# A change to a kernel

A Trainium2 kernel in raw Bass for eight cores. Each change is traced through the code before it is run; then its result is given, and at the end why.

## The inputs

From the reference program:

~~~python
kernel_name = 'mk_hybrid_d1_jaxref_r8_ad1b65'
~~~

The reference program's inputs, by name, type and shape, before any split over the cores:

~~~text
L0_attn_a_x: float32 [4, 1024, 128]
L0_attn_a_w_qkv: float32 [384, 128]
L0_attn_a_b_qkv: float32 [384]
L0_attn_a_w_o: float32 [128, 128]
L0_attn_a_b_o: float32 [128]
L0_attn_b_Wq: float32 [128, 128]
L0_attn_b_bq: float32 [128]
L0_attn_b_Wk: float32 [128, 128]
L0_attn_b_bk: float32 [128]
L0_attn_b_Wv: float32 [128, 128]
L0_attn_b_bv: float32 [128]
L0_attn_b_Wo: float32 [128, 128]
L0_attn_b_bo: float32 [128]
L0_ffn_Wg: float32 [8, 128]
L0_ffn_W1: float32 [8, 352, 128]
L0_ffn_W2: float32 [8, 352, 128]
L0_ffn_W3: float32 [8, 128, 352]
~~~

## The kernel

This version passes the check below. Parts that the changes do not touch are left out, as marked.

~~~python
from contextlib import ExitStack
import concourse.bass as bass
from concourse import mybir
F32 = mybir.dt.float32
F32R = mybir.dt.float32r
I32 = mybir.dt.int32
U32 = mybir.dt.uint32
ALU = mybir.AluOpType
ACT = mybir.ActivationFunctionType
AX_X = mybir.AxisListType.X
CORES = 8
P = 128
B, N, D = 4, 1024, 128
SHARE = CORES // B
OWN = N // SHARE
TILES, OWN_TILES = N // P, OWN // P
E, HID, TOP = 8, 352, 2
NA = 8
NB = 16
DB = D // NB
EPS = 1e-5
CT = 4
CHUNK = CT * P
HID_PARTS = -(-HID // P)
HID_PAD = HID_PARTS * P
ROUND = 1.5 * 2.0 ** 30
# ... lines 27 to 38 left out
SCALE = float(DB) ** -0.5
class Chip:
    def __init__(self, nc, ctx):
        self.nc, self.ctx = nc, ctx
    def sb(self, name, shape, dt=F32):
        return self.ctx.enter_context(self.nc.sbuf_tensor(name, shape, dt))
    def sem(self, name):
        return self.ctx.enter_context(self.nc.semaphore(name))
PACKS = {
# ... lines 48 to 59 left out
class Pack:
    def __init__(self, ctx, nc, name):
        self.name = name
        self.all = ctx.enter_context(nc.sbuf_tensor(name, [P, sum(size(shape) for _, shape in PACKS[name])], F32))
    def __getitem__(self, name):
        at = 0
# ... lines 66 to 75 left out
class Steps:
    def __init__(self, eng, sem):
        self.eng, self.sem, self.n = eng, sem, 0
    def did(self, ins):
        ins.then_inc(self.sem, 1)
        self.n += 1
        return self.n
    def wait(self, n):
        self.eng.wait_ge(self.sem, n)
class Stage:
    def __init__(self, nc, c, ctx, tag):
        self.nc, self.c, self.ctx, self.tag = nc, c, ctx, tag
    def sb(self, name, shape, dt=F32):
        return self.ctx.enter_context(self.nc.sbuf_tensor(f"{self.tag}_{name}", shape, dt))
    def psum(self, name, shape):
        return self.ctx.enter_context(self.nc.psum_tensor(f"{self.tag}_{name}", shape, F32))
    def sem(self, name):
        return self.c.sem(f"{self.tag}_{name}")
def keep_warm(nc, dst, src, count):
    for _ in range(count):
        nc.tensor.matmul(dst, src[:, 0:P], src, start=True, stop=True)
class Norm:
    def __init__(self, nc, c, tag, tiles, by_pool=False):
# ... lines 99 to 111 left out
    def variances(self, own, tiles):
        nc = self.nc
        own.wait(own.n)
        for t in tiles:
            done = own.did(nc.vector.bn_aggr(self.moments[:, t, :], self.stats[:, t, :]))
        own.wait(done)
        at = slice(tiles[0], tiles[-1] + 1)
        nc.vector.tensor_scalar(self.std[:, at], self.moments[:, at, 1], EPS, None, ALU.add).then_inc(self.var_ready, 1)
    def root_by_pool(self, pool, tiles, count):
        at = slice(tiles[0], tiles[-1] + 1)
        pool.wait_ge(self.var_ready, count)
        self.nc.gpsimd.tensor_tensor(self.std[:, at], self.std[:, at], self.c.minus_half[:, at], ALU.pow).then_inc(self.std_ready, 1)
    def root(self, act, tiles, count):
        at = slice(tiles[0], tiles[-1] + 1)
        act.wait_ge(self.var_ready, count)
        self.nc.scalar.activation(self.std[:, at], self.std[:, at], ACT.Sqrt).then_inc(self.std_ready, 1)
    def invert(self, dve, own, tiles, count):
        at = slice(tiles[0], tiles[-1] + 1)
# ... lines 130 to 132 left out
        own.wait(own.did(self.nc.vector.reciprocal(self.std[:, at], self.std[:, at])))
    def invert_for_scalar(self, dve, own, tiles, count, ready):
        at = slice(tiles[0], tiles[-1] + 1)
        self.invert(dve, own, tiles, count)
        self.nc.vector.scalar_tensor_tensor(out=self.shift[:, at], in0=self.moments[:, at, 0], scalar=-1.0, in1=self.std[:, at],
                                            op0=ALU.mult, op1=ALU.mult).then_inc(ready, 1)
    def apply_by_scalar(self, dst, t):
        return self.nc.scalar.activation(dst, self.c.x[:, t, :], ACT.Identity, bias=self.shift[:, t:t + 1],
                                         scale=self.std[:, t:t + 1])
# ... lines 142 to 144 left out
class Padded:
    BY_VECTOR, BY_SCALAR = (0, 1), (2, 3)
    def __init__(self, nc, c, ctx):
        self.nc, self.c = nc, c
        def sb(name, shape, dt=F32):
            return ctx.enter_context(nc.sbuf_tensor(name, shape, dt))
# ... lines 151 to 153 left out
    def zero(self, done):
        for hid in self.hid:
            self.nc.gpsimd.memset(hid[:, HID:], 0.0).then_inc(done, 1)
    def zero_by_scalar(self, done):
        one = self.c.ident[:, 0:1]
        for pads in self.k_pad:
            for pad in pads:
                self.nc.scalar.activation(pad[:], one.broadcast_to([P, N]), ACT.Copy, scale=0.0).then_inc(done, 1)
        for t in range(TILES):
            rows = self.v_all[:, t].rearrange("p h r -> p (h r)")
            self.nc.scalar.activation(rows, one.broadcast_to([P, NB * STRIP]), ACT.Copy, scale=0.0).then_inc(done, 1)
def attention_a(nc, c, io, padded, norm, next_norm):
    HALVES = ((0, CT), (CT, TILES))
    W_CHUNKS = 2
    with ExitStack() as ctx:
# ... lines 169 to 172 left out
        xn = s.sb("xn", [P, TILES, D])
        xnt = s.sb("xnt", [P, N])
# ... lines 175 to 184 left out
        p_y = [s.psum(f"p_y{u}", [P, CT, D]) for u in range(2)]
# ... lines 186 to 192 left out
        xnt_ready = s.sem("xnt_ready")
# ... lines 194 to 202 left out
        y_ready = s.sem("y_ready")
# ... lines 204 to 215 left out
        def _(sp):
            sp.dma_start(c.x[:, 0:CT, :], io["x"][:, 0:CT, :]).then_inc(x_in[0], 16)
            sp.dma_start(first_in.all[:], io["pack_first"]).then_inc(first_here, 16)
            sp.dma_start(c.x[:, CT:, :], io["x"][:, CT:, :]).then_inc(x_in[1], 16)
            sp.dma_start(fold_in.all[:], io["pack_fold"]).then_inc(fold_here, 16)
            sp.dma_start(c.pack_r.all[:], io["pack_r"]).then_inc(routing_here, 16)
            for n in range(W_CHUNKS):
                sp.dma_start(c.w_in[:, w_chunk(n)], io["w_in"][:, w_chunk(n)]).then_inc(w_here[n], 16)
            for e in range(0, E, E // 2):
                at = slice(e, e + E // 2)
                sp.dma_start(c.w_out[:, at], io["w_out"][:, at]).then_inc(later_in, 16)
            sp.dma_start(c.pack_b.all[:], io["pack_b"]).then_inc(later_in, 16)
            sp.wait_ge(first_here, 16)
            sp.dma_start(c.x_rows[0:1, :], c.ident[0:1, 0:D]).then_inc(later_in, 16)
# ... lines 230 to 232 left out
        def _(pool):
# ... lines 234 to 236 left out
            for tiles, codes in c.token_codes.items():
                for t in range(tiles):
                    nc.gpsimd.tensor_scalar(codes[:, t * P:(t + 1) * P], c.pack_r["minus_iota"], -float(tiles), float(t + 1),
                                            ALU.mult, ALU.add).then_inc(zeroed, 1)
        @block.scalar
        def _(act):
# ... lines 243 to 246 left out
            for u, (lo, hi) in enumerate(HALVES):
                act.wait_ge(xt_ready, u + 1)
                nc.scalar.activation(xnt[:, lo * P:hi * P], p_t[u][:], ACT.Copy).then_inc(xnt_ready, 1)
            act.wait_ge(vkwo_ready, 1)
            nc.scalar.activation(vk_wo[:], p_fold[:, 1], ACT.Copy).then_inc(vkwo_copied, 1)
            act.wait_ge(fold_ready, 1)
            nc.scalar.activation(fold[:], p_fold[:, 2], ACT.Copy).then_inc(fold_copied, 1)
            for n in range(W_CHUNKS):
                at = w_chunk(n)
                act.wait_ge(w_here[n], 16)
                nc.scalar.activation(c.w_high[:, at], c.w_in[:, at], ACT.Copy).then_inc(w_high, 1)
# ... lines 258 to 263 left out
        def _(dve):
# ... lines 265 to 275 left out
            for n in range(TILES):
# ... lines 277 to 279 left out
                nc.vector.tensor_tensor(kv[n % 4][:], p_kv[n % 2][:, 0:2 * D], bkv, ALU.add).then_inc(kv_copied, 1)
            dve.wait_ge(fold_here, 16)
            dve.wait_ge(vk_ready, TILES)
            nc.vector.tensor_tensor(vk[:], p_fold[:, 0], mask, ALU.mult).then_inc(vk_masked, 1)
            dve.wait_ge(fold_copied, 1)
            nc.vector.tensor_tensor(bias[:], p_fold[:, 3], bo, ALU.add).then_inc(biased, 1)
# ... lines 286 to 289 left out
            for u, (lo, hi) in enumerate(HALVES):
                dve.wait_ge(y_ready, u + 1)
                own.wait(own.n)
                nc.vector.tensor_tensor(c.x[:, lo:hi, :], c.x[:, lo:hi, :], p_y[u][:], ALU.add).then_inc(x_done, 1)
# ... lines 294 to 298 left out
        def _(pe):
            def vk_of(n):
                pe.wait_ge(kv_copied, n + 1)
                nc.tensor.matmul(p_fold[:, 0], kv[n % 4][:, D:2 * D], kv[n % 4][:, 0:D],
                                 start=n == 0, stop=n == TILES - 1).then_inc(vk_ready, 1)
# ... lines 304 to 311 left out
            for n in range(TILES):
                pe.wait_ge(xnt_ready, n // CT + 1)
# ... lines 314 to 322 left out
            nc.tensor.matmul(p_fold[:, 1], vk[:], wo, start=True, stop=True).then_inc(vkwo_ready, 1)
            pe.wait_ge(vkwo_copied, 1)
            nc.tensor.matmul(p_fold[:, 2], wq, vk_wo[:], start=True, stop=True)
            nc.tensor.matmul(p_fold[:, 3], bq, vk_wo[:], start=True, stop=True).then_inc(fold_ready, 1)
            pe.wait_ge(fold_copied, 1)
            for u, (lo, hi) in enumerate(HALVES):
                for t in range(lo, hi):
                    last = nc.tensor.matmul(p_y[u][:, t - lo, :], xnt[:, t * P:(t + 1) * P], fold[:], start=True, stop=True)
                last.then_inc(y_ready, 1)
            keep_warm(nc, p_t[0][:], xnt[:, 0:CHUNK], WARM_LAST)
def feed_forward(nc, c, padded, tag, T, norm, next_norm=None, out=None):
    S = slots(T)
    ROWS = TOP * T * P
# ... lines 336 to 352 stand in the diff
        first = T == TILES
# ... lines 354 to 360 stand in the diff
        onehot = s.sb("onehot", [P, T, TOP, E])
        chosen = s.sb("chosen", [P, E, PITCH], F32R)
# ... lines 363 to 395 stand in the diff
        p_xnt, p_score, p_rank, p_table = bank[0:2], bank[2:4], bank[4], bank[5]
        p_weight = bank[6]
        p_gate, p_up, p_turn, p_y = bank[0:2], bank[2:4], bank[4], bank[5][:, 0:D]
        p_sum = [bank[6 + u][:, 0:SUM_COLS] for u in range(SUMS)]
        p_back = bank[0:2]
        own_step = sem("own_step")
        xn_ready = sem("xn_ready")
        xnt_ready = sem("xnt_ready")
        xnt_copied = sem("xnt_copied")
        scores_ready = sem("scores_ready")
        consts_ready = sem("consts_ready")
        chosen_ready = sem("chosen_ready")
        rank_ready = sem("rank_ready")
# ... lines 409 to 415 stand in the diff
        silu_done = sem("silu_done")
# ... lines 417 to 422 stand in the diff
            pads_zeroed = sem("pads_zeroed")
            w_low = sem("w_low")
        x_low = sem("x_low")
        weights_ready = sem("weights_ready")
        weight_table_ready = sem("weight_table_ready")
        weight_at_ready = sem("weight_at_ready")
        high_done = sem("high_done")
        low_done = sem("low_done")
        spread_done = sem("spread_done")
        summed = sem("summed")
# ... lines 433 to 440 stand in the diff
        def turned_at(j):
            return j + XT_LEAD + 1
        def sum_half(u):
            first = u * HALF * P
            return p_sum[first // SUM_COLS][:, first % SUM_COLS:first % SUM_COLS + HALF * P]
        block = ctx.enter_context(nc.Block())
        @block.sync
        def _(sp):
            for u, (lo, hi) in enumerate(HALVES):
                if u:
                    sp.wait_ge(xn_ready, HALF)
                sp.dma_start(x_table[:, lo:hi], c.xn[:, lo:hi, :]).then_inc(x_stored, 16)
            if out is not None:
                for u, (lo, hi) in enumerate(HALVES):
                    sp.wait_ge(x_added, u + 1)
                    sp.dma_start(out[:, lo:hi, :], c.x[:, lo:hi, :]).then_inc(stored, 16)
                sp.wait_ge(stored, 32)
        @block.gpsimd
        def _(pool):
            def gather(j):
                nc.gpsimd.indirect_dma_start(x_slot[:, j, :], None, x_rows,
                                             bass.IndirectOffsetOnAxis(ap=x_index[:, j:j + 1].bitcast(U32), axis=0)).then_inc(gathered[j % len(gathered)], 16)
            pool.wait_ge(x_stored, 32)
# ... lines 464 to 474 stand in the diff
            nc.scalar.activation(ones[:], c.pack_r["ones"], ACT.Copy).then_inc(consts_ready, 1)
            for u, (lo, hi) in enumerate(HALVES):
                act.wait_ge(xnt_ready, u + 1)
                nc.scalar.activation(xnt[:, lo * P:hi * P], p_xnt[u][:, 0:HALF * P], ACT.Copy).then_inc(xnt_copied, 1)
# ... lines 479 to 502 stand in the diff
                for u, (lo, hi) in enumerate(HALVES):
                    next_norm.root(act, range(lo, hi), u + 1)
                    if u == 0:
                        for t in range(lo, hi):
                            if t == lo:
                                act.wait_ge(next_shifted, 1)
                            next_norm.apply_by_scalar(c.xn[:, t, :], t)
        @block.vector
        def _(dve):
            own = Steps(dve, own_step)
            def then(ins):
                own.wait(own.did(ins))
# ... lines 515 to 522 stand in the diff
            own.did(nc.vector.memset(keep[:, :, 0:1], 0.0))
            norm.invert(dve, own, range(HALF, T), 2)
            for t in range(HALF, T):
                norm.apply(c.xn[:, t, :], t).then_inc(xn_ready, 1)
            if first:
                split_weights(0)
            for u, (lo, hi) in enumerate(HALVES):
                score = p_score[u][:, 0:HALF * E].rearrange("p (t e) -> p t e", t=HALF)
                dve.wait_ge(scores_ready, u + 1)
                for t in range(lo, hi):
                    last = own.did(nc.vector.max(best[:, t, :], score[:, t - lo, :]))
                own.wait(last)
                for t in range(lo, hi):
                    own.did(nc.vector.max_index(best_at[:, t, :], best[:, t, :], score[:, t - lo, :]))
            own.wait(own.n)
            then(nc.vector.tensor_copy(best_atf[:], best_at[:, :, 0:TOP]))
            then(nc.vector.tensor_tensor(onehot[:], c.iota.unsqueeze(1).unsqueeze(1).broadcast_to([P, T, TOP, E]),
                                         best_atf[:].unsqueeze(3).broadcast_to([P, T, TOP, E]), ALU.is_equal))
            then(nc.vector.tensor_tensor(chosen[:, :, 1:T + 1].rearrange("p e t -> p t e"), onehot[:, :, 0, :], onehot[:, :, 1, :], ALU.add))
            nc.vector.tensor_tensor_scan(running[:].rearrange("p e t -> p (e t)"), keep[:].rearrange("p e t -> p (e t)"),
                                         chosen[:].bitcast(F32).rearrange("p e t -> p (e t)"), 0.0, ALU.mult, ALU.add).then_inc(chosen_ready, 1)
            weights = best[:, :, 0:TOP]
            high, low = (weight_parts[:, n, :].rearrange("p (t k) -> p t k", k=TOP) for n in range(2))
            then(nc.vector.tensor_copy(high, weights))
            own.did(nc.vector.tensor_tensor(low, weights, high.bitcast(F32), ALU.subtract))
            if first:
# ... lines 549 to 618 stand in the diff
                nc.vector.tensor_tensor(c.x[:, lo:hi, :], c.x[:, lo:hi, :], p_back[u][:, 0:HALF * P].rearrange("p (t d) -> p t d", d=D),
                                        ALU.add).then_inc(x_added, 1)
                if next_norm is not None:
                    if u:
                        next_norm.invert_for_scalar(dve, own, range(0, HALF), 1, next_shifted)
                    dve.wait_ge(x_added, u + 1)
                    next_norm.statistics(own, range(lo, hi))
        @block.tensor
        def _(pe):
            for u, (lo, hi) in enumerate(HALVES):
                for t in range(lo, hi):
                    if u:
                        pe.wait_ge(xn_ready, t - lo + 1)
                    last = nc.tensor.transpose(p_xnt[u][:, (t - lo) * P:(t - lo + 1) * P], c.xn[:, t, :], c.ident)
                last.then_inc(xnt_ready, 1)
            for u, (lo, hi) in enumerate(HALVES):
                pe.wait_ge(xnt_copied, u + 1)
                for t in range(lo, hi):
# ... lines 637 to 668 stand in the diff
                    for m, (x_part, w_part) in enumerate(((0, 0), (0, 1), (1, 0))):
                        for n, bank_of in enumerate((p_gate, p_up)):
                            last = nc.tensor.matmul(bank_of[j % 2][:, 0:HID], x_parts[j % 3][:, x_part, :],
                                                    w_parts[w_part][:, bass.ds(experts[j], 1), n, :].rearrange("p a h -> p (a h)"),
# ... lines 673 to 680 stand in the diff
                        last = nc.tensor.transpose(p_turn[:, n * P:(n + 1) * P], hid[(j - HID_LAG) % HID_RING][:, n * P:(n + 1) * P], c.ident)
                if x:
                    nxt = j + XT_LEAD
                    pe.wait_ge(gathered[nxt % len(gathered)], 16 * (nxt // len(gathered) + 1))
                    last = nc.tensor.transpose(p_turn[:, HID_PAD:HID_PAD + P], x_slot[:, nxt, :], c.ident)
                if hidden or x:
# ... lines 687 to 709 stand in the diff
                for t in range(lo, hi):
                    last = nc.tensor.transpose(p_back[u][:, (t - lo) * P:(t - lo + 1) * P], y_sum[u][:, (t - lo) * P:(t - lo + 1) * P], c.ident)
                last.then_inc(back_ready, 1)
def softmax_attention(nc, c, tag, norm, next_norm, padded):
    UT = 2
    UQ = UT * P
    UNITS = GROUPS * OWN_TILES // UT
    HALF = N // 2
    PAIR = HALF // UQ
    PAIRS = TILES // PAIR
    SLOTS = GH * PAIRS
    LEAD = 7
# ... lines 722 to 736 left out
    with ExitStack() as ctx:
        s = Stage(nc, c, ctx, tag)
        sem = s.sem
        whole = [s.sb(f"whole{u}", [P, HALF]) for u in range(2)]
        xn = c.xn
        xnt = [s.sb(f"xnt{u}", [P, HALF]) for u in range(2)]
# ... lines 743 to 755 left out
        bank = [s.psum(f"bank{n}", [P, HALF]) for n in range(8)]
# ... lines 757 to 773 left out
        xnt_ready = sem("xnt_ready")
# ... lines 775 to 800 left out
        y_ready = sem("y_ready")
# ... lines 802 to 809 left out
        def late(step, slot, after=0):
# ... lines 811 to 830 left out
        def own_strip(h, half):
            at = slice(half * HALF, (half + 1) * HALF)
# ... lines 833 to 847 left out
        def _(pool):
# ... lines 849 to 851 left out
            for n in range(FIRST, len(PROJ)):
# ... lines 853 to 860 left out
                nc.gpsimd.tensor_tensor(stack_of(n), whole[n % 2][:], low[n % 2][:].bitcast(F32),
                                        ALU.subtract).then_inc(pool_stack_ready, 1)
                if n == len(PROJ) - 1:
                    own = c.x[:, 0:OWN_TILES, :]
                    pool.wait_ge(bias_copied, 1)
                    nc.gpsimd.tensor_tensor(own, own, bias[:].unsqueeze(1).broadcast_to([P, OWN_TILES, D]),
                                            ALU.add).then_inc(biased, 1)
# ... lines 868 to 870 left out
        def _(act):
            def copy_xt(u):
                act.wait_ge(xt_ready, u + 1)
                nc.scalar.activation(xnt[u][:], bank[3 + u][:], ACT.Copy).then_inc(xnt_ready, 1)
            def alone_of(half):
                act.wait_ge(stack_ready, 2 + half)
                for h in padded.BY_SCALAR:
                    dst, src = own_strip(h, half)
                    nc.scalar.activation(dst, src, ACT.Copy).then_inc(scalar_alone, 1)
            def low_of(n):
# ... lines 881 to 887 left out
                nc.scalar.activation(low[n % 2][:], proj_bank(n)[:], ACT.Identity, bias=low_bias, scale=low_rows).then_inc(low_ready, 1)
# ... lines 889 to 892 left out
            def copy_v(u):
                act.wait_ge(v_ready, u + 1)
                act.wait_ge(ones_ready, 1)
                nc.scalar.activation(v_all[:, u * CT:(u + 1) * CT, :, 0:DB],
                                     bank[3 + u][:].rearrange("p (t h d) -> p t h d", t=CT, h=NB), ACT.Copy).then_inc(v_copied, 1)
            def exp(n):
# ... lines 899 to 901 left out
                nc.scalar.activation(prob[n % (2 * GH)][:].rearrange("p a q -> p (a q)"), e_bank(n)[:], ACT.Exp,
                                     scale=SCALE).then_inc(exp_done, 1)
            def copy_o(n):
# ... lines 905 to 907 left out
                nc.scalar.activation(o_t[n % 2][:], p_o[:, 0:UQ], ACT.Copy).then_inc(o_copied, 1)
            def copy_nat_t(n, src):
                act.wait_ge(nat_t_ready, n + 1)
                nc.scalar.activation(o_nat_t[n][:], src[:, 0:UQ], ACT.Copy).then_inc(nat_t_copied, 1)
# ... lines 912 to 938 left out
        def _(dve):
# ... lines 940 to 954 left out
            def negate_max(u):
                rows = neg_max[u % 2]
# ... lines 957 to 961 left out
                nc.vector.scalar_tensor_tensor(out=rows[:, :, :, MAX_ROW + 1].bitcast(F32R), in0=unit_max[:], scalar=-1.0,
                                               in1=rows[:, :, :, MAX_ROW], op0=ALU.mult, op1=ALU.subtract).then_inc(m_ready, 1)
            def add_max(u):
                g, at = unit(u)
                dve.wait_ge(mt_ready, u + 1)
                queries = q_st[g][:, at:at + UQ]
                nc.vector.tensor_tensor(queries, p_m[:, 0:UQ], queries.bitcast(F32), ALU.add).then_inc(qm_ready, 1)
            def scale_output(u):
                g, at = unit(u)
# ... lines 971 to 975 left out
                nc.vector.tensor_tensor(dst, heads[:, :, :, 0:DB], inv_den[:].unsqueeze(3).broadcast_to([P, UT, GH, DB]),
                                        ALU.mult).then_inc(o_done, 1)
            def add_y(n, src):
                dve.wait_ge(y_ready, n + 1)
                tiles = range(n * UT, (n + 1) * UT)
                at = slice(tiles[0], tiles[-1] + 1)
                nc.vector.tensor_tensor(c.x[:, at, :], c.x[:, at, :], src[:, 0:UQ].rearrange("p (t d) -> p t d", t=UT),
                                        ALU.add).then_inc(x_added, 1)
# ... lines 984 to 999 left out
            nc.vector.tensor_tensor(bias[:], p_m[:, 0:D], c.pack_b["bo_b"], ALU.add).then_inc(bias_copied, 1)
# ... lines 1001 to 1019 left out
        def _(pe):
# ... lines 1021 to 1026 left out
            def project(n):
# ... lines 1028 to 1043 left out
                pe.wait_ge(xnt_ready, half + 1)
                nc.tensor.matmul(proj_bank(n)[:], w[:, g, :], xnt[half][:], start=True, stop=True).then_inc(proj_ready, 1)
            def values(u):
                pe.wait_ge(xnt_ready, u + 1)
# ... lines 1048 to 1054 left out
            def scores(n):
                u, t, h, half = tile_of(n)
                g, at = unit(u)
# ... lines 1058 to 1064 left out
                nc.tensor.matmul(p_s[n % RING][:], q_st[g][:, at + t * P:at + (t + 1) * P],
                                 k_pad[g % 2][h][:, half * HALF:(half + 1) * HALF], start=True, stop=True).then_inc(s_ready, 1)
# ... lines 1067 to 1075 left out
            def scores_t(n):
                u, i = n // SLOTS, n % SLOTS
                g, at = unit(u)
# ... lines 1079 to 1101 left out
            def transpose_output(u):
# ... lines 1103 to 1106 left out
                pe.wait_ge(whole_ready, max(n for n, at in LATE.items() if at < (u + 2, O_T_AT)) - FIRST + 1)
# ... lines 1108 to 1115 left out
            def project_out(n, dst):
# ... lines 1117 to 1120 left out
                last.then_inc(y_ready, 1)
# ... lines 1122 to 1150 left out
                    if step == UNITS and i == OUT_T_AT:
                        transpose_nat(0, p_s[0])
                    if step == UNITS and i == OUT_AT:
                        project_out(0, p_m)
            output(UNITS - 1, PAIRS - 1)
            keep_warm(nc, p_e[0][:], q_st[0][:], WARM_LAST)
            transpose_output(UNITS - 1)
            keep_warm(nc, p_e[0][:], q_st[0][:], WARM_LAST)
            transpose_nat(1, p_s[2])
            keep_warm(nc, p_e[0][:], q_st[0][:], WARM_LAST)
            project_out(1, p_s[0])
            keep_warm(nc, p_e[0][:], q_st[0][:], 2 * WARM_LAST)
def program(nc, io, out):
# ... lines 1164 to 1170 stand in the diff
        c.w_in, c.w_out = c.sb("w_in", [P, E, 2, HID]), c.sb("w_out", [P, E, HID_PARTS, D])
        c.token_codes = {tiles: c.sb(f"token_codes{tiles}", [P, tiles * P]) for tiles in (TILES, OWN_TILES)}
        c.w_high = c.sb("w_high", [P, E, 2, HID], F32R)
        c.x_rows = nc.dram_tensor("x_rows", (1 + TILES * P, D), F32, kind="Internal").ap()
        norms = [Norm(nc, c, f"n{n}", TILES) for n in range(3)] + [Norm(nc, c, "n3", OWN_TILES, by_pool=True)]
        with ExitStack() as kept:
            padded = Padded(nc, c, kept)
            attention_a(nc, c, io, padded, norms[0], norms[1])
            feed_forward(nc, c, padded, "f1", TILES, norms[1], norms[2])
            softmax_attention(nc, c, "s", norms[2], norms[3], padded)
            feed_forward(nc, c, padded, "f2", OWN_TILES, norms[3], out=out)
def layouts(a):
    import numpy as np
# ... lines 1184 to 1191 left out
    def row_codes(tiles):
# ... lines 1193 to 1197 left out
    for keys, (name, low) in enumerate((("q", Q_LOW), ("k", K_LOW))):
# ... lines 1199 to 1203 left out
        rows = slice(low * DB, (low + 1) * DB)
# ... lines 1205 to 1230 left out
    for pack, parts in PACKS.items():
# ... lines 1232 to 1234 left out
    for core in range(CORES):
# ... lines 1236 to 1240 left out
def kernel(**inputs):
# ... lines 1242 to 1251 left out
    parts = [r.results[core]["out"].transpose(1, 0, 2).reshape(OWN, D) for core in range(CORES)]
    return np.concatenate(parts).reshape(B, N, D)
~~~

## The check

Each version is built for the chip and then run in the instruction-level simulator with its race detector on. The run must end, and the outputs must be finite and agree with the reference within bounds. A version can fail by a data race, a semaphore race, a deadlock, NaN or inf, wrong values, a read of memory that it has not written, or a refusal by the build. The simulator fills memory that was never written with NaN and refuses most reads of bytes that still belong to an earlier tile.

## Change 1, to the kernel above

~~~diff
--- before.py
+++ after.py
@@ -336,17 +336,21 @@
     HALF = T // 2
     HALVES = ((0, HALF), (HALF, T))
     ITEMS = T * TOP
-    CODES = S + S % 2
+    FULL = TOP * T
+    PIECES = S + S % 2
+    LAST_OF = E - 1
+    ZEROED = FULL // TILES
     AHEAD = 6
     WARM_RANK, WARM_TABLE, WARM_GATHER = 1, 2, 1
     PITCH = T + 2
     GROUP = 4
     W_PARTS = (0, 3, 4, 5, E)
-    XT_LEAD, HID_LAG, DOWN_LAG, SUM_LAG = 2, 1, 2, 3
+    XT_LEAD, HID_LAG, DOWN_LAG = 2, 1, 2
+    SPREAD_LAG, DONE_LAG, SUM_LAG = 1 + LAST_OF, DOWN_LAG + LAST_OF, 3 + LAST_OF
     SUM_RING = 3
     SUM_COLS = HALF * P
     SUMS = 2
-    STEPS = range(-XT_LEAD, S + SUM_LAG)
+    STEPS = range(-XT_LEAD, FULL + SUM_LAG)
     with ExitStack() as ctx:
         s = Stage(nc, c, ctx, tag)
         sem = s.sem
@@ -354,7 +358,8 @@
         rows = c.pack_r["rows1" if first else "rows2"]
         x_rows = c.x_rows[0:1 + T * P, :]
         x_table = x_rows[1:, :].rearrange("(p t) d -> p t d", t=T)
-        xnt = s.sb("xnt", [P, T * P])
+        xnt = c.both[:, TILES:TILES + T, :].rearrange("p t d -> p (t d)")
+        y_acc = c.both[:, 0:FULL, :]
         best = s.sb("best", [P, T, 8])
         best_at = s.sb("best_at", [P, T, 8], U32)
         best_atf = s.sb("best_atf", [P, T, TOP])
@@ -363,33 +368,37 @@
         running = s.sb("running", [P, E, PITCH], F32R)
         keep = s.sb("keep", [P, E, PITCH])
         before, ones = s.sb("before", [P, P], F32R), s.sb("ones", [P, P], F32R)
-        padded_count = s.sb("padded_count", [P, E + 1])
-        minus_round = s.sb("minus_round", [P, E + 1])
-        bases = s.sb("bases", [P, E + 1])
+        no_counts = s.sb("no_counts", [P, E - 1])
+        bases = s.sb("bases", [P, E])
+        starts = s.sb("starts", [1, E - 1])
+        first_piece = s.sb("first_piece", [1, E - 1])
         place_of = s.sb("place_of", [P, T, E])
         placed = s.sb("placed", [P, T, TOP, E])
         place = s.sb("place", [P, T, TOP])
         code = s.sb("code", [P, T, TOP])
         minus_low = s.sb("minus_low", [P, T, TOP])
-        in_slot = s.sb("in_slot", [P, ITEMS, CODES])
-        slot_value = s.sb("slot_value", [P, ITEMS, CODES], F32R)
+        in_tile = s.sb("in_tile", [P, ITEMS, FULL])
+        tile_value = s.sb("tile_value", [P, ITEMS, FULL], F32R)
+        piece_value = s.sb("piece_value", [P, ITEMS, PIECES], F32R)
         at_row = s.sb("at_row", [P, ITEMS, P], F32R)
+        piece_code = s.sb("piece_code", [P, T, TOP])
+        in_piece = s.sb("in_piece", [P, ITEMS, PIECES])
         weight_parts = s.sb("weight_parts", [P, 2, ITEMS], F32R)
-        slot_weight = s.sb("slot_weight", [P, ITEMS, 2, CODES], F32R)
-        token_at = s.sb("token_at", [P, CODES])
-        weight_at = s.sb("weight_at", [P, CODES])
+        piece_weight = s.sb("piece_weight", [P, ITEMS, 2, PIECES], F32R)
+        token_at = s.sb("token_at", [P, FULL])
+        weight_at = s.sb("weight_at", [P, PIECES])
         token_codes = c.token_codes[T]
         spread = [s.sb(f"spread{u}", [P, T * P], F32R) for u in range(SUM_RING)]
         x_parts = [s.sb(f"x_parts{u}", [P, 2, P], F32R) for u in range(3)]
         y_parts = [s.sb(f"y_parts{u}", [P, 2, D], F32R) for u in range(SUM_RING)]
-        y_sum = [s.sb(f"y_sum{u}", [P, HALF * P]) for u in range(2)]
-        x_index = s.sb("x_index", [P, CODES], I32)
-        ended = s.sb("ended", [1, S, E - 1])
-        experts_over = s.sb("experts_over", [1, S])
-        expert = s.sb("expert", [1, S], I32)
+        x_index = s.sb("x_index", [P, PIECES], I32)
+        begun = s.sb("begun", [1, S, E - 1])
+        whose = s.sb("whose", [1, 2, S])
+        piece = s.sb("piece", [1, 2, S], I32)
         x_slot = s.sb("x_slot", [P, S, D])
+        y_sum = [x_slot[:, u * HALF:(u + 1) * HALF, :].rearrange("p t d -> p (t d)") for u in range(2)]
         hid = padded.hid
-        turned = [s.sb(f"turned{u}", [P, HID_PAD + P]) for u in range(3)]
+        turned = [s.sb(f"turned{u}", [P, HID_PAD]) for u in range(3)]
         w_parts = (c.w_high[:], c.w_in[:].bitcast(F32R))
         silu_warm = s.sb("silu_warm", [P, 1])
         bank = [s.psum(f"bank{n}", [P, 512]) for n in range(8)]
@@ -409,7 +418,7 @@
         item_ready = sem("item_ready")
         table_ready = sem("table_ready")
         index_ready = sem("index_ready")
-        expert_ready = sem("expert_ready")
+        piece_ready = sem("piece_ready")
         x_stored = sem("x_stored")
         gathered = [sem(f"gathered{u}") for u in range(AHEAD + 1)]
         both_ready = sem("both_ready")
@@ -417,6 +426,7 @@
         mult_done = sem("mult_done")
         turn_ready = sem("turn_ready")
         turn_copied = sem("turn_copied")
+        acc_done = sem("acc_done")
         y_ready = sem("y_ready")
         x_high = sem("x_high")
         if first:
@@ -433,8 +443,10 @@
         sum_copied = [sem(f"sum_copied{u}") for u in range(2)]
         back_ready = sem("back_ready")
         x_added = sem("x_added")
-        next_shifted = sem("next_shifted")
-        stored = sem("stored")
+        if next_norm is not None:
+            next_shifted = sem("next_shifted")
+        if out is not None:
+            stored = sem("stored")
         def turns(j):
             hidden, x = 0 <= j - HID_LAG < S, 0 <= j + XT_LEAD < S
             return hidden, x
@@ -464,11 +476,10 @@
             pool.wait_ge(index_ready, 1)
             for j in range(AHEAD):
                 gather(j)
-            for j in range(S):
-                if j + AHEAD < S:
-                    if j:
-                        pool.wait_ge(high_done, j)
-                    gather(j + AHEAD)
+            for j in range(S - AHEAD):
+                if j:
+                    pool.wait_ge(silu_done, j)
+                gather(j + AHEAD)
         @block.scalar
         def _(act):
             nc.scalar.activation(before[:], c.pack_r["before"], ACT.Copy).then_inc(consts_ready, 1)
@@ -479,24 +490,30 @@
             nc.scalar.activation(silu_warm[:], c.ident[:, 0:1], ACT.Silu)
             if first:
                 padded.zero_by_scalar(pads_zeroed)
+            act.wait_ge(x_stored, 32)
+            act.wait_ge(xnt_ready, 2)
+            act.wait_ge(scores_ready, 2)
+            for lo in range(0, FULL, TILES):
+                tiles = y_acc[:, lo:lo + TILES].rearrange("p t d -> p (t d)")
+                nc.scalar.activation(tiles, c.ident[:, 0:1].broadcast_to([P, TILES * D]), ACT.Copy, scale=0.0).then_inc(acc_done, 1)
             for j in STEPS:
                 if 0 <= j < S:
                     act.wait_ge(both_ready, j + 1)
                     nc.scalar.activation(hid[j % HID_RING][:, 0:HID], p_gate[j % 2][:, 0:HID], ACT.Silu).then_inc(silu_done, 1)
-                x = j + XT_LEAD
-                if x < S:
-                    act.wait_ge(turn_copied, turned_at(j))
-                    nc.scalar.activation(x_parts[x % 3][:, 0, :], turned[j % 3][:, HID_PAD:], ACT.Copy).then_inc(x_high, 1)
-                done = j - DOWN_LAG
-                if 0 <= done < S:
-                    if done == 0:
-                        act.wait_ge(weight_at_ready, 1)
-                    act.wait_ge(y_ready, done + 1)
+                hidden, x = turns(j)
+                if hidden or x:
+                    act.wait_ge(turn_ready, turned_at(j))
+                if x:
+                    nc.scalar.activation(x_parts[(j + XT_LEAD) % 3][:, 0, :], p_turn[:, HID_PAD:HID_PAD + P], ACT.Copy).then_inc(x_high, 1)
+                if hidden:
+                    nc.scalar.activation(turned[(j - HID_LAG) % 3][:], p_turn[:, 0:HID_PAD], ACT.Copy).then_inc(turn_copied, 1)
+                done = j - DONE_LAG
+                if 0 <= done < FULL:
+                    act.wait_ge(acc_done, ZEROED + done + LAST_OF + 1)
                     if done >= SUM_RING:
                         act.wait_ge(summed, done - SUM_RING + 1)
-                    nc.scalar.activation(y_parts[done % SUM_RING][:, 0, :], p_y, ACT.Copy,
-                                         scale=weight_at[:, done:done + 1]).then_inc(high_done, 1)
-            act.wait_ge(summed, S)
+                    nc.scalar.activation(y_parts[done % SUM_RING][:, 0, :], y_acc[:, done, :], ACT.Copy).then_inc(high_done, 1)
+            act.wait_ge(summed, FULL)
             nc.scalar.activation(y_sum[0][:], sum_half(0), ACT.Copy).then_inc(sum_copied[0], 1)
             if next_norm is not None:
                 nc.scalar.activation(silu_warm[:], c.ident[:, 0:1], ACT.Sqrt)
@@ -515,8 +532,8 @@
             def split_weights(n):
                 for e in range(*W_PARTS[n:n + 2]):
                     nc.vector.tensor_tensor(c.w_in[:, e].bitcast(F32R), c.w_in[:, e], c.w_high[:, e].bitcast(F32), ALU.subtract).then_inc(w_low, 1)
-            own.did(nc.vector.memset(minus_round[:], -ROUND))
-            own.did(nc.vector.memset(padded_count[:, 0:1], ROUND))
+            own.did(nc.vector.memset(no_counts[:], 0.0))
+            own.did(nc.vector.memset(bases[:, 0:1], 0.0))
             own.did(nc.vector.memset(chosen[:].bitcast(F32), 0.0))
             ones_set = own.did(nc.vector.memset(keep[:], 1.0))
             own.wait(ones_set)
@@ -549,70 +566,81 @@
                 split_weights(1)
             dve.wait_ge(rank_ready, 1)
             rank = p_rank[:, 0:E * PITCH].rearrange("p (e t) -> p t e", e=E)
-            then(nc.vector.tensor_scalar(padded_count[:, 1:], rank[:, T, :], (P - 1) / 2.0, ROUND, ALU.add, ALU.add))
-            then(nc.vector.tensor_tensor_scan(bases[:], padded_count[:], minus_round[:], 0.0, ALU.add, ALU.add))
+            then(nc.vector.tensor_tensor_scan(bases[:, 1:E], rank[:, T, 0:E - 1], no_counts[:], 0.0, ALU.add, ALU.add))
             then(nc.vector.tensor_tensor(place_of[:], rank[:, 0:T, :], bases[:, 0:E].unsqueeze(1).broadcast_to([P, T, E]), ALU.add))
             then(nc.vector.tensor_tensor(placed[:], onehot[:], place_of[:].unsqueeze(2).broadcast_to([P, T, TOP, E]), ALU.mult))
             then(nc.vector.tensor_reduce(place[:], placed[:], axis=AX_X, op=ALU.add))
             then(nc.vector.tensor_scalar(code[:], place[:], -(P - 1) / 2.0, ROUND, ALU.add, ALU.add))
             then(nc.vector.scalar_tensor_tensor(out=minus_low[:], in0=code[:], scalar=-ROUND, in1=place[:], op0=ALU.add, op1=ALU.subtract))
             items = code[:].rearrange("p t k -> p (t k)")
-            then(nc.vector.tensor_tensor(in_slot[:], c.pack_r["slot_code"][:, 0:CODES].unsqueeze(1).broadcast_to([P, ITEMS, CODES]),
-                                         items.unsqueeze(2).broadcast_to([P, ITEMS, CODES]), ALU.is_equal))
-            own.did(nc.vector.tensor_tensor(
-                slot_value[:], in_slot[:], rows.rearrange("p t k -> p (t k)").unsqueeze(2).broadcast_to([P, ITEMS, CODES]), ALU.mult))
+            then(nc.vector.scalar_tensor_tensor(out=piece_code[:], in0=best_atf[:], scalar=float(P), in1=code[:], op0=ALU.mult, op1=ALU.add))
+            row_codes = rows.rearrange("p t k -> p (t k)").unsqueeze(2)
+            then(nc.vector.tensor_tensor(in_piece[:], c.pack_r["slot_code"][:, 0:PIECES].unsqueeze(1).broadcast_to([P, ITEMS, PIECES]),
+                                         piece_code[:].rearrange("p t k -> p (t k)").unsqueeze(2).broadcast_to([P, ITEMS, PIECES]),
+                                         ALU.is_equal))
+            own.did(nc.vector.tensor_tensor(piece_value[:], in_piece[:], row_codes.broadcast_to([P, ITEMS, PIECES]), ALU.mult))
             own.wait(own.n)
             low = minus_low[:].rearrange("p t k -> p (t k)")
             for n in range(0, ITEMS, GROUP):
                 nc.vector.tensor_tensor(at_row[:, n:n + GROUP, :], c.pack_r["minus_iota"].unsqueeze(1).broadcast_to([P, GROUP, P]),
                                         low[:, n:n + GROUP].unsqueeze(2).broadcast_to([P, GROUP, P]), ALU.is_equal).then_inc(item_ready, 1)
             for n in range(2):
-                nc.vector.tensor_tensor(slot_weight[:, :, n, :], in_slot[:],
-                                        weight_parts[:, n, :].bitcast(F32).unsqueeze(2).broadcast_to([P, ITEMS, CODES]),
+                nc.vector.tensor_tensor(piece_weight[:, :, n, :], in_piece[:],
+                                        weight_parts[:, n, :].bitcast(F32).unsqueeze(2).broadcast_to([P, ITEMS, PIECES]),
                                         ALU.mult).then_inc(weights_ready, 1)
+            then(nc.vector.tensor_tensor(in_tile[:], c.pack_r["slot_code"][:, 0:FULL].unsqueeze(1).broadcast_to([P, ITEMS, FULL]),
+                                         items.unsqueeze(2).broadcast_to([P, ITEMS, FULL]), ALU.is_equal))
+            nc.vector.tensor_tensor(tile_value[:], in_tile[:], row_codes.broadcast_to([P, ITEMS, FULL]), ALU.mult).then_inc(weights_ready, 1)
             if first:
                 split_weights(2)
             dve.wait_ge(table_ready, 1)
-            nc.vector.tensor_copy(x_index[:], p_table[:, 0:CODES]).then_inc(index_ready, 1)
-            then(nc.vector.tensor_tensor(ended[:], bases[0:1, 1:E].unsqueeze(1).broadcast_to([1, S, E - 1]),
-                                         c.pack_r["slot_at"][0:1, 0:S].unsqueeze(2).broadcast_to([1, S, E - 1]), ALU.is_le))
-            then(nc.vector.tensor_reduce(experts_over[:], ended[:], axis=AX_X, op=ALU.add))
-            nc.vector.tensor_copy(expert[:], experts_over[:]).then_inc(expert_ready, 1)
-            own.did(nc.vector.tensor_copy(token_at[:], p_table[:, 0:CODES]))
+            nc.vector.tensor_copy(x_index[:], p_table[:, 0:PIECES]).then_inc(index_ready, 1)
+            then(nc.vector.tensor_scalar(starts[:], bases[0:1, 1:E], -(P - 1) / 2.0, ROUND, ALU.add, ALU.add))
+            then(nc.vector.scalar_tensor_tensor(out=first_piece[:], in0=starts[:], scalar=ROUND + P * (FULL - 1), in1=c.pack_r["slot_at"][0:1, 1:E],
+                                                op0=ALU.min, op1=ALU.add))
+            then(nc.vector.tensor_tensor(begun[:], first_piece[:].unsqueeze(1).broadcast_to([1, S, E - 1]),
+                                         c.pack_r["slot_code"][0:1, 0:S].unsqueeze(2).broadcast_to([1, S, E - 1]), ALU.is_le))
+            then(nc.vector.tensor_reduce(whose[:, 0, :], begun[:], axis=AX_X, op=ALU.add))
+            then(nc.vector.scalar_tensor_tensor(out=whose[:, 1, :], in0=c.pack_r["slot_at"][0:1, 0:S], scalar=1.0 / P, in1=whose[:, 0, :],
+                                                op0=ALU.mult, op1=ALU.subtract))
+            nc.vector.tensor_copy(piece[:], whose[:]).then_inc(piece_ready, 1)
             dve.wait_ge(weight_table_ready, 1)
-            then(nc.vector.tensor_copy(weight_at[:], p_weight[:, 0:CODES]))
-            nc.vector.tensor_tensor(weight_at[:], weight_at[:], p_weight[:, CODES:2 * CODES], ALU.add).then_inc(weight_at_ready, 1)
+            own.did(nc.vector.tensor_copy(token_at[:], p_weight[:, 2 * PIECES:2 * PIECES + FULL]))
+            then(nc.vector.tensor_copy(weight_at[:], p_weight[:, 0:PIECES]))
+            nc.vector.tensor_tensor(weight_at[:], weight_at[:], p_weight[:, PIECES:2 * PIECES], ALU.add).then_inc(weight_at_ready, 1)
             dve.wait_ge(weight_at_ready, 1)
             if first:
                 split_weights(3)
             for j in STEPS:
-                nxt = j - 1
-                if 0 <= nxt < S:
+                nxt = j - SPREAD_LAG
+                if 0 <= nxt < FULL:
                     if nxt >= SUM_RING:
                         dve.wait_ge(summed, nxt - SUM_RING + 1)
                     nc.vector.tensor_scalar(spread[nxt % SUM_RING][:], token_codes[:], token_at[:, nxt:nxt + 1], None,
                                             ALU.is_equal).then_inc(spread_done, 1)
-                hidden, x = turns(j)
-                if hidden or x:
-                    dve.wait_ge(turn_ready, turned_at(j))
-                    at = slice(0 if hidden else HID_PAD, HID_PAD + P if x else HID_PAD)
-                    nc.vector.tensor_copy(turned[j % 3][:, at], p_turn[:, at]).then_inc(turn_copied, 1)
                 if 0 <= j < S:
                     dve.wait_ge(silu_done, j + 1)
                     h = hid[j % HID_RING][:, 0:HID]
                     nc.vector.tensor_tensor(h, h, p_up[j % 2][:, 0:HID], ALU.mult).then_inc(mult_done, 1)
-                if x:
+                if turns(j)[1]:
                     nxt = j + XT_LEAD
                     dve.wait_ge(x_high, nxt + 1)
                     parts = x_parts[nxt % 3]
-                    nc.vector.tensor_tensor(parts[:, 1, :], turned[j % 3][:, HID_PAD:], parts[:, 0, :].bitcast(F32), ALU.subtract).then_inc(x_low, 1)
+                    nc.vector.tensor_tensor(parts[:, 1, :], p_turn[:, HID_PAD:HID_PAD + P], parts[:, 0, :].bitcast(F32),
+                                            ALU.subtract).then_inc(x_low, 1)
                 done = j - DOWN_LAG
                 if 0 <= done < S:
+                    here = y_acc[:, bass.ds(dve.value_load(piece[0:1, 1, done:done + 1], min_val=0, max_val=FULL - 1), 1), :].rearrange("p a d -> p (a d)")
+                    dve.wait_ge(acc_done, ZEROED + done)
+                    dve.wait_ge(y_ready, done + 1)
+                    nc.vector.scalar_tensor_tensor(out=here, in0=p_y, scalar=weight_at[:, done:done + 1], in1=here,
+                                                   op0=ALU.mult, op1=ALU.add).then_inc(acc_done, 1)
+                done = j - DONE_LAG
+                if 0 <= done < FULL:
                     dve.wait_ge(high_done, done + 1)
                     parts = y_parts[done % SUM_RING]
-                    nc.vector.scalar_tensor_tensor(out=parts[:, 1, :], in0=p_y, scalar=weight_at[:, done:done + 1],
-                                                   in1=parts[:, 0, :].bitcast(F32), op0=ALU.mult, op1=ALU.subtract).then_inc(low_done, 1)
-            dve.wait_ge(summed, S)
+                    nc.vector.tensor_tensor(parts[:, 1, :], y_acc[:, done, :], parts[:, 0, :].bitcast(F32), ALU.subtract).then_inc(low_done, 1)
+            dve.wait_ge(summed, FULL)
             nc.vector.tensor_copy(y_sum[1][:], sum_half(1)).then_inc(sum_copied[1], 1)
             for u, (lo, hi) in enumerate(HALVES):
                 dve.wait_ge(back_ready, u + 1)
@@ -637,32 +665,36 @@
                     last = nc.tensor.matmul(p_score[u][:, (t - lo) * E:(t - lo + 1) * E], xnt[:, t * P:(t + 1) * P], c.pack_r["wg"],
                                             start=True, stop=True)
                 last.then_inc(scores_ready, 1)
-            keep_warm(nc, bank[7][:], xnt[:, 0:CHUNK], WARM_RANK)
+            keep_warm(nc, bank[7][:], c.pack_first.all[:, 0:CHUNK], WARM_RANK)
             pe.wait_ge(consts_ready, 2)
             pe.wait_ge(chosen_ready, 1)
             nc.tensor.matmul(p_rank[:, 0:E * PITCH], ones[:], running[:].rearrange("p e t -> p (e t)"),
                              start=True, stop=False, skip_group_check=True)
             nc.tensor.matmul(p_rank[:, 0:E * PITCH].rearrange("p (e t) -> p e t", e=E)[:, :, 0:T], before[:], chosen[:, :, 1:T + 1],
                              start=False, stop=True, skip_group_check=True).then_inc(rank_ready, 1)
-            keep_warm(nc, bank[7][:], xnt[:, 0:CHUNK], WARM_TABLE)
+            keep_warm(nc, bank[7][:], c.pack_first.all[:, 0:CHUNK], WARM_TABLE)
             for n in range(ITEMS):
                 if n % GROUP == 0:
                     pe.wait_ge(item_ready, n // GROUP + 1)
-                last = nc.tensor.matmul(p_table[:, 0:CODES], at_row[:, n, :], slot_value[:, n, :], start=n == 0, stop=n == ITEMS - 1)
+                last = nc.tensor.matmul(p_table[:, 0:PIECES], at_row[:, n, :], piece_value[:, n, :], start=n == 0, stop=n == ITEMS - 1)
             last.then_inc(table_ready, 1)
             pe.wait_ge(weights_ready, 2)
             for n in range(ITEMS):
-                last = nc.tensor.matmul(p_weight[:, 0:2 * CODES], at_row[:, n, :], slot_weight[:, n].rearrange("p a s -> p (a s)"),
+                nc.tensor.matmul(p_weight[:, 0:2 * PIECES], at_row[:, n, :], piece_weight[:, n].rearrange("p a s -> p (a s)"),
+                                 start=n == 0, stop=n == ITEMS - 1)
+            pe.wait_ge(weights_ready, 3)
+            for n in range(ITEMS):
+                last = nc.tensor.matmul(p_weight[:, 2 * PIECES:2 * PIECES + FULL], at_row[:, n, :], tile_value[:, n, :],
                                         start=n == 0, stop=n == ITEMS - 1)
             last.then_inc(weight_table_ready, 1)
-            keep_warm(nc, bank[7][:], xnt[:, 0:CHUNK], WARM_GATHER)
-            pe.wait_ge(expert_ready, 1)
+            keep_warm(nc, bank[7][:], c.pack_first.all[:, 0:CHUNK], WARM_GATHER)
+            pe.wait_ge(piece_ready, 1)
             if first:
                 pe.wait_ge(w_low, E)
             experts = {}
             for j in STEPS:
                 if 0 <= j < S:
-                    experts[j] = pe.value_load(expert[0:1, j:j + 1], min_val=0, max_val=E - 1)
+                    experts[j] = pe.value_load(piece[0:1, 0, j:j + 1], min_val=0, max_val=E - 1)
                     pe.wait_ge(x_low, j + 1)
                     if j >= 2:
                         pe.wait_ge(mult_done, j - 1)
@@ -673,8 +705,10 @@
                                                     start=m == 0, stop=m == 2)
                     last.then_inc(both_ready, 1)
                 hidden, x = turns(j)
+                if hidden and j > HID_LAG:
+                    pe.wait_ge(turn_copied, j - HID_LAG)
                 if (hidden or x) and j > STEPS[0]:
-                    pe.wait_ge(turn_copied, turned_at(j - 1))
+                    pe.wait_ge(x_low, min(j - 1 + XT_LEAD, S - 1) + 1)
                 if hidden:
                     pe.wait_ge(mult_done, j - HID_LAG + 1)
                     for n in range(HID_PARTS):
@@ -687,23 +721,23 @@
                     last.then_inc(turn_ready, 1)
                 done = j - DOWN_LAG
                 if 0 <= done < S:
-                    pe.wait_ge(turn_copied, turned_at(done + HID_LAG))
+                    pe.wait_ge(turn_copied, done + 1)
                     if done >= 1:
-                        pe.wait_ge(low_done, done)
+                        pe.wait_ge(acc_done, ZEROED + done)
                     for n in range(HID_PARTS):
-                        last = nc.tensor.matmul(p_y, turned[(done + HID_LAG) % 3][:, n * P:(n + 1) * P],
+                        last = nc.tensor.matmul(p_y, turned[done % 3][:, n * P:(n + 1) * P],
                                                 c.w_out[:, bass.ds(experts[done], 1), n, :].rearrange("p a d -> p (a d)"),
                                                 start=n == 0, stop=n == HID_PARTS - 1)
                     last.then_inc(y_ready, 1)
                 added = j - SUM_LAG
-                if added >= 0:
+                if 0 <= added < FULL:
                     pe.wait_ge(spread_done, added + 1)
                     pe.wait_ge(low_done, added + 1)
                     for n in range(2):
                         for m in range(SUMS):
                             last = nc.tensor.matmul(p_sum[m], y_parts[added % SUM_RING][:, n, :],
                                                     spread[added % SUM_RING][:, m * SUM_COLS:(m + 1) * SUM_COLS],
-                                                    start=added == 0 and n == 0, stop=added == S - 1 and n == 1)
+                                                    start=added == 0 and n == 0, stop=added == FULL - 1 and n == 1)
                     last.then_inc(summed, 1)
             for u, (lo, hi) in enumerate(HALVES):
                 pe.wait_ge(sum_copied[u], 1)
@@ -1164,7 +1198,8 @@
     with ExitStack() as ctx:
         c = Chip(nc, ctx)
         c.x = c.sb("x", [P, TILES, D])
-        c.xn = c.sb("xn", [P, TILES, D])
+        c.both = c.sb("both", [P, 2 * TILES, D])
+        c.xn = c.both[:, 0:TILES, :]
         c.minus_half = c.sb("minus_half", [P, OWN_TILES])
         c.pack_first, c.pack_fold, c.pack_r, c.pack_b = (Pack(ctx, nc, name) for name in PACKS)
         c.ident, c.iota = c.pack_first["ident"], c.pack_r["iota"]
~~~

### Trace

1. The hunks, in order.
- Constants: FULL = TOP*T (16, then 8), PIECES, ZEROED, LAST_OF = 7; lags SPREAD 8, DONE 9, SUM 10; STEPS ends at FULL+10.
- `xnt` and `y_acc` become views of `c.both`.
- Tables: `padded_count`, `minus_round`, `in_slot` and `slot_*` give way to piece and tile tables. `y_sum` aliases `x_slot`, and `turned` loses its x columns.
- Semaphores: `piece_ready` and `acc_done` are new; `next_shifted` and `stored` become conditional.
- Pool gathers wait on `silu_done`.
- ACT zeroes `y_acc`, copies x and hidden from `p_turn` (bank 4), and copies `y_acc` into `y_parts`.
- DVE builds unpadded bases, piece codes and `piece`, and accumulates p_y into `y_acc` at a loaded index.
- PE: warm-up source, two groups in `p_weight`, new waits.
- `program`: `c.both` of 2*TILES tiles, with `c.xn` its first half.

2. Arithmetic. ROUND has ulp 128, so `code` is ROUND + 128*tile. `piece_code` is ROUND + 128*(tile+expert), exact in fp32. Places are sorted by expert, so tile and expert both never decrease and their sum names one pair. The largest sum is 15+7 = 22 for T=8 and 7+7 = 14 for T=4. `slots` is left out; the old padded scheme needs up to 23 and 15 slots, which matches. The tables `slot_code` and `slot_at` are left out; their old comparisons fit ROUND+128s and 128s.

3. Can the loaded tile leave 0..FULL-1? `first_piece` is ROUND+128*(min(tile_e, FULL-1)+e). With w experts begun, s-w is at least tile_w and at most tile_(w+1), capped at 15; at s=22, w=7 it is 15. A base of exactly 2048 rounds to tile 16 and `ALU.min` brings it to 15. An empty piece gets weight 0 and row 0, which SP filled from `ident`. The index closes in range.

4. Bases: `tensor_tensor_scan(bases[:, 1:E], rank[:, T, 0:E - 1], no_counts[:], ...)` has one PSUM and one SBUF input, legal for VectorE. Column 0 comes from the memset, and `no_counts` is set before. `first_piece`, `begun`, `whose` and `piece` each follow a `then`.

5. `p_weight`: columns 0:48, then 48:64, inside 512. The second start clears bits and not data, by the Trainium skill's PSUM page, and the first group is already finished. PE waits `weights_ready` 2 and then 3, all incremented by DVE. `token_at` is read after `then` and `weight_at_ready`.

6. `y_acc` zeroing. For T=8 it covers xn and xnt. ACT waits `x_stored` 32 (both DMA reads), `xnt_ready` 2 (PE reads of xn) and `scores_ready` 2 (PE reads of xnt). The warm matmuls no longer read xnt. ZEROED is 2 then 1, equal to the loop trips. The width of `pack_first` is left out; it must reach 512 columns.

7. Does `dve.value_load(piece...)` precede the landing of `piece`? The first use is j=2. DVE has by then waited `silu_done` 1, behind `both_ready`, behind PE's `piece_ready` wait. Closed.

8. Accumulation. At j=2 DVE waits `acc_done` ZEROED+0 and `y_ready` 1; at j=12 it handles piece 10 after ZEROED+10. ACT at j=12 reads tile 3 after ZEROED+11, so pieces 0..10 are in. Tile 3 only takes pieces 3..10, and piece 11 goes to tile 4 or above, so the overlap touches other bytes. Last for T=8: j=24, tile 15, ZEROED+23 = all pieces. T=4: j=16, tile 7, ZEROED+15. Both meet their counts.

9. Rings.
- `turned[(j-1)%3]`: its old reader is the y matmul at PE step j-2, ahead of the turn PE signals at j. MATMULs complete in order.
- `x_parts`: ACT at j has `both_ready` j+1, past the reader at j-1.
- `hid`: the same wait covers the transpose of j-2, enough for a ring of two.
- Gather 7 reuses `gathered[0]` after `silu_done` 1, which follows PE's wait for gather 0.
- `y_sum` is written after `summed` FULL; every slot was transposed by then.

10. Cycle? PE j's turn needs `x_low` j+2, from DVE j-1, from `x_high` of ACT j-1, from `turn_ready` of PE j-1. PE's y at j needs `turn_copied` j-1, from ACT j-1. DVE low at j needs ACT high at j, which needs DVE's acc at j, issued before it. PE sum at j needs low from DVE j-1 and spread from j-2. Spread at j needs `summed` j-10, from PE j-1. No cycle; the last sum, 15, is at j=25, inside STEPS.

11. Bank 4 inside one step. ACT issues `activation(x_parts..., p_turn[:, HID_PAD:HID_PAD + P], ...).then_inc(x_high, 1)` and next `activation(turned..., p_turn[:, 0:HID_PAD], ...).then_inc(turn_copied, 1)`. DVE waits `x_high, nxt + 1` and reads `p_turn[:, HID_PAD:HID_PAD + P]`. HID_PAD is 384, so both ranges share one 512-column bank and all partitions. At j=1, `x_high` reaches 4 after the first ACTIVATE; the second then reads columns 0..383 while DVE may read 384..511. Does anything order them? `turn_copied` is waited on only by PE, and `mult_done` comes before. DVE's earlier `silu_done` wait is for ACT's previous work. Nothing orders the pair, at j=1 through S-3, on both layers.

12. Does that matter, both being reads? The Trainium skill's PSUM page counts ScalarE-read against VectorE-read on one bank and quadrant as a collision, even at disjoint columns. Before the change DVE alone read `p_turn`, and ACT read the SBUF copy. In attention, DVE waits `fold_copied` before reading `p_fold[:, 3]`, beside ACT's read of `p_fold[:, 2]`. Whether the detector reports read-read pairs is not printed.

13. PE against those readers: at j it waits `turn_copied` j-1 and `x_low` for step j-1, so its writes are ordered. `p_y` is held by `acc_done`, `p_gate` by `mult_done`.

14. Space: persistent memory grows 4 KiB per partition; in the first feed-forward `xnt` and `y_sum` give back 8 KiB. The other stages' totals cannot be formed.

15. Weighing: arithmetic, lags, rings and aliases close. The one open place is bank 4, read by ACT and DVE with no order from j=1 on. The forecast is a PSUM bank conflict there, with a pass close behind should only pairs with a write be judged.

Verdict before the run: it fails with a data race (chance of passing: 50 in 100).

### Result

The version failed with a data race.

~~~text
PsumBankConflict: PSUM bank conflict (core 0): DVE READ(f1_bank4) and the earlier Activation READ(f1_bank4) both use PSUM bank 4, partitions 0-31, and nothing orders them: the earlier instruction is Activation instruction #45 and engine DVE is only synchronized with Activation instructions through #44.
Prior Instruction I-447 : ACT Activation out=[dt.float32@f1_turned0_set:[[384, 128], [1, 384]]] in=[dt.float32@f1_bank4_set:[[512, 128], [1, 384]], 0, 1, 0] func=ActivationFunctionType.Copy  update:S[f1_turn_copied]++1
Current Instruction I-722 : DVE TensorTensor wait:S[f1_x_high]>=4 out=[dt.float32r@f1_x_parts0_set+128:[[256, 128], [1, 128]]] in=[dt.float32@f1_bank4_set+384:[[512, 128], [1, 128]], dt.float32@f1_x_parts0_set:[[256, 128], [1, 128]]] op=AluOpType.subtract  update:S[f1_x_low]++1
~~~

## Trying a fix

Step 11 already found this fault. Its two bank 4 readers are Activation #45 (I-447), columns 0 to 383 into `turned0`, and DVE I-722, columns from 384, released by `f1_x_high` >= 4 at j=1. DVE is synchronized only through #44, so DVE must also wait for `turn_copied`.

~~~diff
--- before.py
+++ after.py
@@ -626,4 +626,6 @@
                     nxt = j + XT_LEAD
                     dve.wait_ge(x_high, nxt + 1)
+                    if turns(j)[0]:
+                        dve.wait_ge(turn_copied, j - HID_LAG + 1)
                     parts = x_parts[nxt % 3]
                     nc.vector.tensor_tensor(parts[:, 1, :], p_turn[:, HID_PAD:HID_PAD + P], parts[:, 0, :].bitcast(F32),
~~~

At j=1 `turn_copied` reaches 1 with the second ACTIVATE, and at each later j it reaches j, so both reads are ordered on both layers. ACT's next read follows PE's `x_low` wait. No cycle arises: that ACTIVATE needs the turn of step j, whose `mult_done` j DVE issued at j-1. The remaining risk is a fault the early stop hid, such as loaded tile indices, accumulation values or the second layer's tables; that weighs less than the closed fault. Chance of passing: 80 in 100.

The patched version passed the check.

The run confirms that waiting for `turn_copied` at `j - HID_LAG + 1` orders the two bank 4 reads, and that no second fault was hidden in the simulator; the patched version was not run on a chip. The patch cures the fault. It gives up the overlap of DVE's subtract with ACT's hidden copy and keeps the rest of the change.

## Why change 1 failed

The deciding rule, from the Trainium skill's PSUM page and borne out by the message, is that two engines may not use one bank and quadrant unordered, two reads included.

Before the change only DVE read `p_turn`, and ACT took x from the SBUF copy in `turned`. A chip would be harmed when the reads overlap in time: the page measured such reads raising `PSUM_COLLISION` with mostly wrong data. This kernel on a chip: not run.

The trace in hindsight. Step 11 decided it, and it holds.

Step 12 left open whether the detector reports two reads; the result settles that it does. The patched version keeps the `y_acc` accumulation, the lags and the piece tables and passes, which settles in the simulator the doubts of steps 2, 6 and 14 about the left-out `slots`, the pack tables, the width of `pack_first` and space. Those steps, and the ring size in step 9, rested on left-out lines. A chance of 50 was cautious for a pair already shown unordered and covered by a skill page.

To carry over. When a change lets a second engine read a PSUM bank, check that each engine's access to that bank is ordered against every access of the other that touches the same 32-partition quadrant, reads and disjoint columns included. A semaphore raised by the first of two reads does not cover the second.
